# A change to a kernel

A Trainium2 kernel in Tile for eight cores. Each change is traced through the code before it is run; then its result is given, and at the end why.

## The inputs

From the reference program:

~~~python
kernel_name = 'mk_macaron_d1_jaxref_r4_499d14'
~~~

The reference program's inputs, by name, type and shape, before any split over the cores:

~~~text
L0_attn_x: bfloat16 [16, 512, 256]
L0_attn_norm_w: bfloat16 [256]
L0_attn_norm_b: bfloat16 [256]
L0_attn_Win: bfloat16 [256, 1024]
L0_attn_conv_w: bfloat16 [512, 1, 4]
L0_attn_conv_b: bfloat16 [512]
L0_attn_dt_w: bfloat16 [512, 512]
L0_attn_dt_b: bfloat16 [512]
L0_attn_A_log: bfloat16 [512, 64]
L0_attn_D: bfloat16 [512]
L0_attn_Bp: bfloat16 [512, 64]
L0_attn_Cp: bfloat16 [512, 64]
L0_attn_Wout: bfloat16 [512, 256]
L0_ffn_kernel: bfloat16 [256, 256]
L0_ffn_bias: bfloat16 [256]
L0_ffn_a: bfloat16 [256, 16]
L0_ffn_b: bfloat16 [16, 256]
~~~

## The kernel

This version passes the check below. Parts that the changes do not touch are left out, as marked.

~~~python
from contextlib import ExitStack
from concourse import bass, mybir
BF = mybir.dt.bfloat16
F32 = mybir.dt.float32
I32 = mybir.dt.int32
ALU = mybir.AluOpType
AF = mybir.ActivationFunctionType
ET = mybir.EngineType
AX = mybir.AxisListType
P = 128
NB = 2
T = 512
NT = NB * T
DM = 256
DI = 512
NS = 64
# ... lines 17 to 24 stand in the diff
MAGIC = 12582912.0
HALF = (slice(0, 64), slice(64, 128))
def input_shard_spec():
    return {"L0_attn_x": (("core_a", "core_b", "hbm"), None, None)}
def kernel(tc, ins, outs):
    nc = tc.nc
    V, S, G, PE = nc.vector, nc.scalar, nc.gpsimd, nc.tensor
    x = ins["L0_attn_x"]
    w = {k[len("L0_attn_"):] if k.startswith("L0_attn_") else k[len("L0_"):]: v for k, v in ins.items()}
    out = outs[0]
    with ExitStack() as top:
        cp = top.enter_context(tc.sbuf_pool(name="const", bufs=1))
# ... lines 37 to 43 stand in the diff
        weff = cp.tile([P, 2, DM], BF, name="weff")
        hbias = cp.tile([1, DM], BF, name="hbias")
        wout = cp.tile([P, 4, DM], BF, name="wout")
        x1 = cp.tile([P, NJ, DM], F32, name="x1")
        szT = cp.tile([P, 4, NT], BF, name="szT")
        xsDT = cp.tile([P, 4, NT], BF, name="xsDT")
        uts = [cp.tile([P, DI], BF, name=f"u{j}") for j in range(NJ)]
        bct = cp.tile([P, NJ, 2 * NS], BF, name="bct")
# ... lines 52 to 58 stand in the diff
                            pattern=[[step, n]], channel_multiplier=cm)
        ep = top.enter_context(tc.sbuf_pool(name="decay", bufs=2))
        dp = top.enter_context(tc.sbuf_pool(name="dd", bufs=2))
        bp = top.enter_context(tc.sbuf_pool(name="bwin", bufs=3))
        cbp = top.enter_context(tc.sbuf_pool(name="cbd", bufs=2))
        bwin, dds, es, ys, cbds = {}, {}, {}, {}, {}
        def prep_half(hb, eng):
            j, hh = divmod(hb, 2)
            bw = bp.tile([P, 32, 64], BF, name="bw")
            eng.tensor_tensor(bw[:], id64[:, hh * 32:hh * 32 + 32].unsqueeze(2).to_broadcast([P, 32, 64]),
                              bct[:, j, 0:NS].unsqueeze(1).to_broadcast([P, 32, 64]), ALU.mult)
            bwin[hb] = bw
        def prep_cw(hb, eng):
            hh = hb % 2
            flat = cw[hh][:].rearrange("p a b -> p (a b)")
            dst = bass.AP(flat.tensor, flat.offset + 32 * hh, [list(flat.ap[0]), [65, 32]])
            eng.tensor_copy(dst, ct[:, hb * 32:hb * 32 + 32])
        def prep_cb(j, eng):
# ... lines 77 to 100 stand in the diff
                psM = pre.enter_context(tc.psum_pool(name="psM", bufs=4))
                xa = [pp.tile([P, 4, DM], BF, name=f"xa{jh}") for jh in range(2)]
                def load_x(jh):
                    for b in range(NB):
                        nc.sync.dma_start(out=xa[jh][HALF[b]],
                                          in_=x[b, jh * 256:(jh + 1) * 256].rearrange("(j t) m -> t j m", t=64))
                kw = pp.tile([P, 2, DM], BF, name="kw")
                S.dma_start(out=kw[:], in_=w["ffn_kernel"][:, :].rearrange("(k p) f -> p k f", p=P))
                load_x(0)
                la = pp.tile([P, 2, 16], BF, name="la")
                S.dma_start(out=la[:], in_=w["ffn_a"][:, :].rearrange("(k p) f -> p k f", p=P))
                lb = pp.tile([16, DM], BF, name="lb")
                S.dma_start(out=lb[:], in_=w["ffn_b"][:, :])
                bias_raw = pp.tile([1, DM], BF, name="bias_raw")
                S.dma_start(out=bias_raw[:], in_=w["ffn_bias"][:].unsqueeze(0))
                win = pp.tile([P, 2, 2 * DI], BF, name="win")
                winr = w["Win"][:, :].rearrange("(k p) f -> p k f", p=P)
                nc.sync.dma_start(out=win[:, :, 0:DI], in_=winr[:, :, 0:DI])
                load_x(1)
                al = pp.tile([P, 8, NS], BF, name="al")
                for h in range(2):
                    S.dma_start(out=al[HALF[h]], in_=w["A_log"][:, :].rearrange("(k p) f -> p k f", p=64))
                vr = pp.tile([16, P], BF, name="vr")
                for i, nm in enumerate(("conv_b", "dt_b", "D")):
                    nc.sync.dma_start(out=vr[4 * i:4 * i + 4, :], in_=w[nm][:].rearrange("(k p) -> k p", p=P))
                nc.sync.dma_start(out=vr[12:14, :], in_=w["norm_w"][:].rearrange("(k p) -> k p", p=P))
                nc.sync.dma_start(out=vr[14:16, :], in_=w["norm_b"][:].rearrange("(k p) -> k p", p=P))
                cvr = pp.tile([4, P * 4], BF, name="cvr")
                nc.sync.dma_start(out=cvr[:], in_=w["conv_w"][:, 0, :].rearrange("(k p) f -> k (p f)", p=P))
                dtw = pp.tile([P, 4, DI], BF, name="dtw")
                nc.sync.dma_start(out=dtw[:], in_=w["dt_w"][:, :].rearrange("(k p) f -> p k f", p=P))
                bcw = pp.tile([P, 4, 2 * NS], BF, name="bcw")
                nc.sync.dma_start(out=bcw[:, :, 0:NS], in_=w["Bp"][:, :].rearrange("(k p) f -> p k f", p=P))
# ... lines 134 to 193 stand in the diff
                def ln1_apply(jh):
                    pt = psT.tile([P, 1024], BF, name="pt")
                    for jj in range(4):
                        j = jh * 4 + jj
                        V.tensor_scalar(xn[jh][:, jj, :], xa[jh][:, jj, :], mv[:, j, 0:1], rs[:, j:j + 1], ALU.subtract, ALU.mult)
                        for k in range(2):
                            PE.transpose(pt[:, (k * 4 + jj) * P:(k * 4 + jj + 1) * P], xn[jh][:, jj, k * P:(k + 1) * P], ident[:])
                    S.activation(xnT[jh][:], pt[:].rearrange("p (k j c) -> p k j c", k=2, j=4), AF.Copy)
# ... lines 202 to 255 stand in the diff
                        V.tensor_scalar(xn[jh][:, jj, :], x1[:, j, :], mv2[:, j, 0:1], rs2[:, j:j + 1], ALU.subtract, ALU.mult)
                        for k in range(2):
# ... lines 258 to 288 stand in the diff
                        for k in range(2):
                            PE.matmul(pm[:], lhsT=win[:, k, d * P:(d + 1) * P], rhs=hT[jh][:, k, :], start=(k == 0), stop=(k == 1))
                        dst = xp[jh][:, d, :, 3:259].rearrange("p b (j t) -> p j b t", t=64)
                        if d % 2 == 0:
                            V.tensor_copy(dst, split_b(pm[:]))
                        else:
                            S.activation(dst, split_b(pm[:]), AF.Copy)
                    if jh == 0:
                        G.tensor_copy(xp[1][:, :, :, 0:3], xp[0][:, :, :, 256:259])
                def conv(jh):
                    for d in range(4):
                        pm = psM.tile([P, 512], F32, name="pm")
                        for k in range(4):
                            PE.matmul(pm[:], lhsT=dg[:, d, k, :],
                                      rhs=xp[jh][:, d, :, k:k + 256].rearrange("p b (j t) -> p j b t", t=64),
                                      start=(k == 0), stop=(k == 3))
                        S.activation(xsT[:, d, tok(jh)], pm[:], AF.Silu, bias=vv[:, d:d + 1])
                def dtproj(jh):
                    for d in range(4):
                        pm = psM.tile([P, 512], F32, name="pm")
# ... lines 309 to 327 stand in the diff
                        j = jh * 4 + jj
                        for k in range(4):
                            PE.matmul(pm[:, jj * P:(jj + 1) * P], lhsT=xsT[:, k, j * P:(j + 1) * P], rhs=bcw[:, k, :],
                                      start=(k == 0), stop=(k == 3))
                    V.tensor_copy(bct[:, jh * 4:jh * 4 + 4, :], pm[:].rearrange("p (j f) -> p j f", j=4))
                    pm = psM.tile([P, 512], F32, name="pm")
                    for b in range(NB):
                        for k in range(4):
# ... lines 336 to 377 stand in the diff
                yp = scan.enter_context(tc.psum_pool(name="y", bufs=2))
                def outer(t, p):
                    h = hp.tile([P, 512], F32, name="h")
                    n = PIECES[p]
                    for s in range(2):
                        PE.matmul(h[HALF[s], :n], lhsT=bwin[t // 32][HALF[s], t % 32, :],
                                  rhs=uts[t // 64][HALF[s], OFFS[p]:OFFS[p + 1]],
                                  start=True, stop=(t == 0), skip_group_check=True)
                    return h
                def ymm(t, g):
                    j = t // 64
                    if t % 64 == 0:
                        ys[j] = yp.tile([P, DI], F32, name="y")
                        for s in range(2):
                            PE.matmul(ys[j][HALF[1 - s], :], lhsT=cbds[j][HALF[s], :], rhs=uts[j][HALF[s], :],
                                      start=True, stop=False, skip_group_check=True)
                    if g is not None:
                        for s in range(2):
                            PE.matmul(ys[j][HALF[1 - s], :], lhsT=cw[(t // 32) % 2][HALF[s], t % 32, :], rhs=g[HALF[s], :],
                                      start=False, stop=(t % 64 == 63), skip_group_check=True)
                    if t % 64 == 63:
                        S.activation(uts[j][:], ys[j][:], AF.Copy)
# ... lines 400 to 408 stand in the diff
                        g = gp.tile([P, DI], BF, name="g")
                        for p in range(3):
                            n = PIECES[p]
                            V.tensor_tensor(g[:, OFFS[p]:OFFS[p + 1]], hs[p][:, :n], es[k][:, r, OFFS[p]:OFFS[p + 1]], ALU.mult)
                            if t < T - 1:
                                h = nxt
                                for s in range(2):
                                    PE.matmul(h[HALF[s], :n], lhsT=id64[HALF[s], :], rhs=g[HALF[s], OFFS[p]:OFFS[p + 1]],
                                              start=False, stop=True, skip_group_check=True)
                                hs[p] = h
                                tn, pn = (t, p + 1) if p < 2 else (t + 1, 0)
                                if tn < T - 1:
# ... lines 421 to 433 stand in the diff
                        if t >= T - TB + 2 and t < T - TB + 10:
                            d = t - (T - TB + 2)
                            S.activation(szT[:, d // 2, (d % 2) * 512:(d % 2 + 1) * 512], szT[:, d // 2, (d % 2) * 512:(d % 2 + 1) * 512], AF.Silu)
                        gprev = g
                    ymm(T - 1, gprev)
        with ExitStack() as post:
            qp = post.enter_context(tc.sbuf_pool(name="post", bufs=4))
            qs = post.enter_context(tc.sbuf_pool(name="posts", bufs=1))
            psA = post.enter_context(tc.psum_pool(name="psA", bufs=2))
            psB = post.enter_context(tc.psum_pool(name="psB", bufs=2))
            psC = post.enter_context(tc.psum_pool(name="psC", bufs=2))
            psD = post.enter_context(tc.psum_pool(name="psD", bufs=2))
            SEND = ((0, 1), (2, 3), (4, 5), (6,), (7,))
            mine = [qs.tile([P, len(js), DM], BF, name=f"mine{i}") for i, js in enumerate(SEND)]
            every = [qs.tile([P, 8, len(js) * DM], BF, name=f"every{i}") for i, js in enumerate(SEND)]
            yas, obs, x2s, x2ns, mvs = {}, {}, {}, {}, {}
            def s_gate(j):
                ya = psA.tile([P, 4, P], F32, name="ya")
                for d in range(4):
                    PE.matmul(ya[:, d, :], lhsT=uts[j][:, d * P:(d + 1) * P], rhs=perm[:], start=True, stop=False)
                    PE.matmul(ya[:, d, :], lhsT=ident[:], rhs=xsDT[:, d, j * P:(j + 1) * P], start=False, stop=True)
                yg = qp.tile([P, 4, P], BF, name="yg")
                V.tensor_tensor(yg[:], ya[:], szT[:, :, j * P:(j + 1) * P], ALU.mult)
                ob = psB.tile([P, DM], F32, name="ob")
                for d in range(4):
                    PE.matmul(ob[:], lhsT=yg[:, d, :], rhs=wout[:, d, :], start=(d == 0), stop=(d == 3))
                obs[j] = ob
            def s_norm(j):
                x2 = qp.tile([P, DM], F32, name="x2")
                V.tensor_add(x2[:], obs[j][:], x1[:, j, :])
                st3 = qp.tile([P, 6], F32, name="st3")
                mv3 = qp.tile([P, 2], F32, name="mv3")
                rs3 = qp.tile([P, 1], F32, name="rs3")
                V.bn_stats(st3[:], x2[:])
                V.bn_aggr(mv3[:], st3[:])
                V.tensor_scalar(rs3[:], mv3[:, 1:2], EPS, None, ALU.add)
                G.tensor_tensor(rs3[:], rs3[:], negh[:, 0:1], ALU.pow)
                x2s[j] = x2
                mvs[j] = (mv3, rs3)
# ... lines 473 to 479 stand in the diff
                x2T = qp.tile([P, 2, P], BF, name="x2T")
                S.activation(x2T[:], pt[:], AF.Copy)
                pf = psD.tile([P, DM], F32, name="pf")
                PE.matmul(pf[:], lhsT=ones[:], rhs=hbias[:], start=True, stop=False)
                for k in range(2):
                    PE.matmul(pf[:], lhsT=x2T[:, k, :], rhs=weff[:, k, :], start=False, stop=(k == 1))
                yas[j] = pf
            def s_out(j):
                i = next(i for i, js in enumerate(SEND) if j in js)
                V.tensor_add(mine[i][:, j - SEND[i][0], :], yas[j][:], x2s[j][:])
                return i if j == SEND[i][-1] else None
            with tc.collective(replica_groups=[list(range(8))], shared_outs=[e[:] for e in every], sems=len(SEND)) as cc:
                sent = []
                def send(i):
                    cc.remote_dma_broadcast_einops(every[i][:], mine[i][:].rearrange("p j f -> p (j f)"), remote_sem=cc.sems[i],
                                                   repeat="R p f -> S p R f")
                def receive(i):
                    cc.wait_inc(cc.sems[i], 16, acquire=[every[i][:]])
                    for jj, j in enumerate(SEND[i]):
                        for b in range(NB):
                            eng = nc.sync if b == 0 else S
                            eng.dma_start(out=out[b::2, j * 64:(j + 1) * 64, :].rearrange("r t m -> t r m"),
                                          in_=every[i][HALF[b], :, jj * DM:(jj + 1) * DM])
                for step in range(NJ + 3):
                    if 3 <= step:
                        i = s_out(step - 3)
                        if i is not None:
                            send(i)
                    if 2 <= step < NJ + 2:
                        s_ffn(step - 2)
                    if 1 <= step < NJ + 1:
                        s_norm(step - 1)
                    if step < NJ:
# ... lines 513 to 515 left out
~~~

## The check

Each version is built for the chip and then run in the instruction-level simulator with its race detector on. The run must end, and the outputs must be finite and agree with the reference within bounds. A version can fail by a data race, a semaphore race, a deadlock, NaN or inf, wrong values, a read of memory that it has not written, or a refusal by the build. The simulator fills memory that was never written with NaN and refuses most reads of bytes that still belong to an earlier tile. Tile gives a tile its slot at its first write; tiles of one tag take their slots in the order in which the code first writes them, while other ready work may be reordered; a deadlock over slots is found when the kernel is built.

## Change 1, to the kernel above

~~~diff
--- before.py
+++ after.py
@@ -17,8 +17,11 @@
 NJ = 8
 TB = 32
 NBLK = T // TB
-SL = 512 // TB
-NQ = 64 // SL
+BLOCKS = [(0, 8), (8, 8), (16, 16)] + [(t0, TB) for t0 in range(TB, T, TB)]
+LENS = (8, 16, 32)
+NQ = {n: n // 8 for n in LENS}
+UNITS = [(bi, i) for bi, (_, n) in enumerate(BLOCKS) for i in range(n)]
+LEAD = 16
 PIECES = (171, 171, 170)
 OFFS = (0, 171, 342, 512)
 EPS = 1e-5
@@ -37,7 +40,7 @@
         ident = cp.tile([P, P], BF, name="ident")
         id64 = cp.tile([P, 64], BF, name="id64")
         perm = cp.tile([P, P], BF, name="perm")
-        mask16 = cp.tile([P, SL], BF, name="mask16")
+        mask16 = cp.tile([P, 512 // TB], BF, name="mask16")
         negh = cp.tile([P, NJ], F32, name="negh")
         V.memset(negh[:], -0.5)
         ones = cp.tile([1, P], BF, name="ones")
@@ -52,7 +55,8 @@
         cb = cp.tile([P, NJ], F32, name="cb")
         ct = cp.tile([P, T], BF, name="ct")
         dtS = cp.tile([P, 8, T], BF, name="dtS")
-        aw = cp.tile([P, 8, NQ, NS], BF, name="aw")
+        aw = {TB: cp.tile([P, 8, NQ[TB], NS], BF, name="aw")}
+        masks = {}
         cw = [cp.tile([P, 32, 64], BF, name=f"cw{h}") for h in range(2)]
         def diag_from(dst, n, base, cm, step):
             G.affine_select(out=dst, in_=dst, compare_op=ALU.not_equal, fill=1.0, base=base,
@@ -77,24 +81,31 @@
             c = cbp.tile([P, 64], BF, name="cbd")
             eng.tensor_scalar(c[:], id64[:], cb[:, j:j + 1], None, ALU.mult)
             cbds[j] = c
-        def prep_dd(k, engs):
-            dd = dp.tile([P, 8, SL, TB], BF, name="dd")
+        def prep_dd(bi, engs):
+            t0, n = BLOCKS[bi]
+            c = 512 // n
+            dd = dp.tile([P, 8, 512], BF, name="dd")
             for e in range(8):
-                engs[e].tensor_tensor(dd[:, e], mask16[:].unsqueeze(2).to_broadcast([P, SL, TB]),
-                                      dtS[:, e, k * TB:(k + 1) * TB].unsqueeze(1).to_broadcast([P, SL, TB]), ALU.mult)
-            dds[k] = dd
+                m = masks[n][:].rearrange("p (c t) -> p c t", t=n) if n in masks else mask16[:].unsqueeze(2).to_broadcast([P, c, n])
+                engs[e].tensor_tensor(dd[:, e].rearrange("p (c t) -> p c t", t=n), m,
+                                      dtS[:, e, t0:t0 + n].unsqueeze(1).to_broadcast([P, c, n]), ALU.mult)
+            dds[bi] = dd
         with ExitStack() as work:
             ap = work.enter_context(tc.psum_pool(name="a", bufs=2))
-            def decay_unit(k, i):
-                if i == 0:
+            def decay_unit(bi, i):
+                t0, n = BLOCKS[bi]
+                c = 512 // n
+                k = t0 // TB
+                if t0 % TB == 0 and i == 0:
                     es[k] = ep.tile([P, TB, DI], BF, name="E")
-                e, q = divmod(i, NQ)
-                a = ap.tile([P, SL, TB], F32, name="a")
+                e, q = divmod(i, NQ[n])
+                a = ap.tile([P, 512], F32, name="a")
                 for s in range(2):
-                    PE.matmul(a[HALF[s]], lhsT=aw[HALF[1 - s], e, q, :], rhs=dds[k][HALF[1 - s], e],
+                    PE.matmul(a[HALF[s]], lhsT=aw[n][HALF[1 - s], e, q, :], rhs=dds[bi][HALF[1 - s], e],
                               start=True, stop=True, skip_group_check=True)
-                d0 = e * 64 + q * SL
-                S.activation(es[k][:, :, d0:d0 + SL].rearrange("p t d -> p d t"), a[:], AF.Exp)
+                d0 = e * 64 + q * c
+                S.activation(es[k][:, t0 % TB:t0 % TB + n, d0:d0 + c].rearrange("p t d -> p d t"),
+                             a[:].rearrange("p (d t) -> p d t", t=n), AF.Exp)
             with ExitStack() as pre:
                 pp = pre.enter_context(tc.sbuf_pool(name="pre", bufs=1))
                 psT = pre.enter_context(tc.psum_pool(name="psT", bufs=2))
@@ -134,60 +145,48 @@
                 nc.sync.dma_start(out=bcw[:, :, NS:2 * NS], in_=w["Cp"][:, :].rearrange("(k p) f -> p k f", p=P))
                 nc.sync.dma_start(out=win[:, :, DI:2 * DI], in_=winr[:, :, DI:2 * DI])
                 nc.sync.dma_start(out=wout[:], in_=w["Wout"][:, :].rearrange("(k p) f -> p k f", p=P))
-                G.memset(ident[:], 0.0)
-                diag_from(ident[:], P, 0, 1, -1)
-                G.memset(id64[:], 0.0)
-                diag_from(id64[:], 64, 0, 1, -1)
-                diag_from(id64[:], 64, -64, 1, -1)
-                G.memset(perm[:], 0.0)
-                diag_from(perm[:], P, -64, 1, -1)
-                diag_from(perm[:], P, 64, 1, -1)
-                V.memset(ones[:], 1.0)
-                for h in range(2):
-                    V.memset(cw[h][:], 0.0)
-                V.tensor_add(mask16[:], id64[:, 0:SL], id64[:, SL:2 * SL])
-                for q in range(2, NQ):
-                    V.tensor_add(mask16[:], mask16[:], id64[:, q * SL:(q + 1) * SL])
-                mq = pp.tile([P, NQ], F32, name="mq")
-                V.tensor_reduce(out=mq[:], in_=id64[:].rearrange("p (q r) -> p q r", r=SL), axis=AX.X, op=ALU.add)
-                kf = pp.tile([P, 2 * DM], F32, name="kf")
-                S.activation(kf[:], kw[:].rearrange("p k f -> p (k f)"), AF.Copy)
+                vv = pp.tile([P, 32], F32, name="vv")
                 am = pp.tile([P, 1], F32, name="am")
-                V.tensor_reduce(out=am[:], in_=kw[:].rearrange("p k f -> p (k f)"), axis=AX.X, op=ALU.max,
-                                apply_absolute_value=True)
                 amb = pp.tile([P, 1], BF, name="amb")
-                V.tensor_copy(amb[:], am[:])
-                pt = psT.tile([P, 1024], BF, name="pt")
-                PE.transpose(pt[0:1, 0:P], amb[:], ident[:])
                 g1 = pp.tile([1, 1], F32, name="g1")
-                V.reduce_max(out=g1[:], in_=pt[0:1, 0:P], axis=AX.X)
                 g1b = pp.tile([1, 1], BF, name="g1b")
-                V.tensor_copy(g1b[:], g1[:])
-                pm = psM.tile([P, 512], F32, name="pm")
-                PE.matmul(pm[:, 0:1], lhsT=ones[:], rhs=g1b[:], start=True, stop=True)
                 laT = pp.tile([16, 2, P], BF, name="laT")
-                pt = psT.tile([P, 1024], BF, name="pt")
-                for k in range(2):
-                    PE.transpose(pt[0:16, k * P:(k + 1) * P], la[:, k, :], ident[:])
-                S.activation(laT[:], pt[0:16, 0:2 * P].rearrange("p (k f) -> p k f", k=2), AF.Copy)
-                pl = psM.tile([P, 512], F32, name="pm")
-                for k in range(2):
-                    PE.matmul(pl[:, k * DM:(k + 1) * DM], lhsT=laT[:, k, :], rhs=lb[:], start=True, stop=True)
                 sc = pp.tile([P, 8], F32, name="sc")
                 mx, s0, shi, slo, inv, nh, nl, rr = (sc[:, i:i + 1] for i in range(8))
+                qc = pp.tile([P, 2 * DM], F32, name="qc")
+                qd = pp.tile([P, 2 * DM], F32, name="qd")
+                mq = {n: pp.tile([P, NQ[n]], F32, name=f"mq{n}") for n in (16, 32)}
+                aw[8] = pp.tile([P, 8, 1, NS], BF, name="aw8")
+                aw[16] = pp.tile([P, 8, 2, NS], BF, name="aw16")
+                masks[8] = pp.tile([P, 512], BF, name="m8")
+                masks[16] = pp.tile([P, 512], BF, name="m16")
+                warm = pp.tile([P, 1], F32, name="warm")
                 st = pp.tile([P, NJ, 6], F32, name="st")
                 mv = pp.tile([P, NJ, 2], F32, name="mv")
                 rs = pp.tile([P, NJ], F32, name="rs")
                 xn = [pp.tile([P, 4, DM], BF, name=f"xn{jh}") for jh in range(2)]
                 xnT = [pp.tile([P, 2, 4, P], BF, name=f"xnT{jh}") for jh in range(2)]
+                hT = [t[:].rearrange("p k j c -> p k (j c)") for t in xnT]
                 st2 = pp.tile([P, NJ, 6], F32, name="st2")
                 mv2 = pp.tile([P, NJ, 2], F32, name="mv2")
                 rs2 = pp.tile([P, NJ], F32, name="rs2")
-                hT = [t[:].rearrange("p k j c -> p k (j c)") for t in xnT]
-                def ln1_stats(jh):
-                    for j in range(jh * 4, jh * 4 + 4):
-                        V.bn_stats(st[:, j, :], xa[jh][:, j % 4, :])
+                dg = pp.tile([P, 4, 4, P], BF, name="dg")
+                xp = [pp.tile([P, 4, NB, 259], BF, name=f"xp{jh}") for jh in range(2)]
+                xsT = xsDT
+                dtT = [pp.tile([P, 4, 512], BF, name=f"dtT{jh}") for jh in range(2)]
+                af = dtT[1][:].rearrange("p d t -> p (d t)")[:, 0:1024].bitcast(F32).rearrange("p (k s) -> p k s", k=8)
+                bcp = qc[:].rearrange("p (j s) -> p j s", j=NJ)
+                kwf = kw[:].rearrange("p k f -> p (k f)")
+                def tok(jh):
+                    return slice(jh * 512, (jh + 1) * 512)
+                def split_b(ap):
+                    return ap.rearrange("p (j b t) -> p j b t", b=NB, t=64)
+                def ln1_stats(jh, jjs):
+                    for jj in jjs:
+                        j = jh * 4 + jj
+                        V.bn_stats(st[:, j, :], xa[jh][:, jj, :])
                         V.bn_aggr(mv[:, j, :], st[:, j, :])
+                def ln1_rs(jh):
                     r = slice(jh * 4, jh * 4 + 4)
                     V.tensor_scalar(rs[:, r], mv[:, r, 1], EPS, None, ALU.add)
                     G.tensor_tensor(rs[:, r], rs[:, r], negh[:, r], ALU.pow)
@@ -202,54 +201,27 @@
                 def split(hi, lo, src):
                     V.tensor_single_scalar(hi.bitcast(I32), src.bitcast(I32), -4096, ALU.bitwise_and)
                     V.tensor_sub(lo, src, hi)
-                V.tensor_copy(mx, pm[:, 0:1])
-                V.tensor_scalar(s0, mx, 1.0 / 7.0, None, ALU.mult)
-                split(shi, slo, s0)
-                V.scalar_tensor_tensor(rr, shi, -7.0, mx, ALU.mult, ALU.add)
-                V.scalar_tensor_tensor(rr, slo, -7.0, rr, ALU.mult, ALU.add)
-                V.scalar_tensor_tensor(s0, rr, 1.0 / 7.0, s0, ALU.mult, ALU.add)
-                V.reciprocal(inv, s0)
-                split(shi, slo, s0)
-                V.tensor_scalar(nh, shi, -1.0, None, ALU.mult)
-                V.tensor_scalar(nl, slo, -1.0, None, ALU.mult)
-                qc = pp.tile([P, 2 * DM], F32, name="qc")
-                qd = pp.tile([P, 2 * DM], F32, name="qd")
-                ln1_stats(0)
-                V.tensor_scalar(qc[:], kf[:], inv, -0.5, ALU.mult, ALU.add)
-                V.tensor_scalar(qc[:], qc[:], MAGIC, MAGIC, ALU.add, ALU.subtract)
-                V.tensor_scalar(qc[:], qc[:], 0.5, None, ALU.add)
-                ln1_apply(0)
-                V.scalar_tensor_tensor(qd[:], qc[:], nh, kf[:], ALU.mult, ALU.add)
-                V.scalar_tensor_tensor(qd[:], qc[:], nl, qd[:], ALU.mult, ALU.add)
-                V.scalar_tensor_tensor(qd[:], qd[:], inv, qc[:], ALU.mult, ALU.add)
-                V.tensor_scalar(qd[:], qd[:], MAGIC, MAGIC, ALU.add, ALU.subtract)
-                V.tensor_scalar(qd[:], qd[:], -8.0, 7.0, ALU.max, ALU.min)
-                V.scalar_tensor_tensor(qd[:], qd[:], s0, pl[:], ALU.mult, ALU.add)
-                V.tensor_scalar(weff[:].rearrange("p k f -> p (k f)"), qd[:], 0.5, None, ALU.mult)
-                V.tensor_scalar(hbias[:], bias_raw[:], 0.5, None, ALU.mult)
-                def ffn1(jh):
-                    pms = []
-                    for jp in range(2):
-                        pm = psM.tile([P, 512], F32, name="pm")
-                        pms.append(pm)
-                        for i in range(2):
-                            jj = jp * 2 + i
-                            o = pm[:, i * DM:(i + 1) * DM]
-                            PE.matmul(o, lhsT=ident[:], rhs=xa[jh][:, jj, :], start=True, stop=False)
-                            PE.matmul(o, lhsT=ones[:], rhs=hbias[:], start=False, stop=False)
-                            for k in range(2):
-                                PE.matmul(o, lhsT=xnT[jh][:, k, jj, :], rhs=weff[:, k, :], start=False, stop=(k == 1))
-                        j = jh * 4 + jp * 2
-                        S.activation(x1[:, j:j + 2, :], pm[:].rearrange("p (j f) -> p j f", j=2), AF.Copy)
-                    return pms
-                def ln2(jh, pms):
-                    for jj in range(4):
-                        j = jh * 4 + jj
+                def ffn1(jh, jp):
+                    pm = psM.tile([P, 512], F32, name="pm")
+                    for i in range(2):
+                        jj = jp * 2 + i
+                        o = pm[:, i * DM:(i + 1) * DM]
+                        PE.matmul(o, lhsT=ident[:], rhs=xa[jh][:, jj, :], start=True, stop=False)
+                        PE.matmul(o, lhsT=ones[:], rhs=hbias[:], start=False, stop=False)
+                        for k in range(2):
+                            PE.matmul(o, lhsT=xnT[jh][:, k, jj, :], rhs=weff[:, k, :], start=False, stop=(k == 1))
+                    j = jh * 4 + jp * 2
+                    S.activation(x1[:, j:j + 2, :], pm[:].rearrange("p (j f) -> p j f", j=2), AF.Copy)
+                def ln2_stats(jh, jp):
+                    j0 = jh * 4 + jp * 2
+                    for j in range(j0, j0 + 2):
                         V.bn_stats(st2[:, j, :], x1[:, j, :])
+                    for j in range(j0, j0 + 2):
                         V.bn_aggr(mv2[:, j, :], st2[:, j, :])
-                    r = slice(jh * 4, jh * 4 + 4)
+                    r = slice(j0, j0 + 2)
                     V.tensor_scalar(rs2[:, r], mv2[:, r, 1], 1.0 + EPS, EPS * EPS, ALU.mult, ALU.add)
                     G.tensor_tensor(rs2[:, r], rs2[:, r], negh[:, r], ALU.pow)
+                def ln2_apply(jh):
                     pt = psT.tile([P, 1024], BF, name="pt")
                     for jj in range(4):
                         j = jh * 4 + jj
@@ -258,31 +230,6 @@
                             PE.transpose(pt[:, (k * 4 + jj) * P:(k * 4 + jj + 1) * P], xn[jh][:, jj, k * P:(k + 1) * P], ident[:])
                     S.activation(hT[jh][:, 0, :], pt[:, 0:512], AF.Identity, scale=vv[:, 12:13], bias=vv[:, 14:15])
                     V.tensor_scalar(hT[jh][:, 1, :], pt[:, 512:1024], vv[:, 13:14], vv[:, 15:16], ALU.mult, ALU.add)
-                pms0 = ffn1(0)
-                pt = psT.tile([P, 1024], BF, name="pt")
-                PE.transpose(pt[:, 0:16], vr[:], ident[0:16, 0:16])
-                for f in range(4):
-                    PE.transpose(pt[:, 16 + 4 * f:20 + 4 * f], cvr[:].rearrange("k (p f) -> k p f", f=4)[:, :, f], ident[0:4, 0:4])
-                vv = pp.tile([P, 32], F32, name="vv")
-                V.tensor_copy(vv[:], pt[:, 0:32])
-                ln1_stats(1)
-                ln1_apply(1)
-                ln2(0, pms0)
-                pms1 = ffn1(1)
-                dg = pp.tile([P, 4, 4, P], BF, name="dg")
-                for d in range(4):
-                    for k in range(4):
-                        V.tensor_scalar(dg[:, d, k, :], ident[:], vv[:, 16 + 4 * k + d:17 + 4 * k + d], None, ALU.mult)
-                af = kf[:].rearrange("p (k s) -> p k s", k=8)
-                S.activation(af, al[:], AF.Exp)
-                xp = [pp.tile([P, 4, NB, 259], BF, name=f"xp{jh}") for jh in range(2)]
-                V.memset(xp[0][:, :, :, 0:3], 0.0)
-                xsT = xsDT
-                dtT = [pp.tile([P, 4, 512], BF, name=f"dtT{jh}") for jh in range(2)]
-                def tok(jh):
-                    return slice(jh * 512, (jh + 1) * 512)
-                def split_b(ap):
-                    return ap.rearrange("p (j b t) -> p j b t", b=NB, t=64)
                 def inproj(jh):
                     for d in range(4):
                         pm = psM.tile([P, 512], F32, name="pm")
@@ -309,19 +256,22 @@
                         for k in range(4):
                             PE.matmul(pm[:], lhsT=dtw[:, k, d * P:(d + 1) * P], rhs=xsT[:, k, tok(jh)], start=(k == 0), stop=(k == 3))
                         S.activation(dtT[jh][:, d, :], pm[:], AF.Softplus, bias=vv[:, 4 + d:5 + d])
-                def dt_by_state(jh):
+                def dt_by_state(jh, eng):
                     for b in range(NB):
                         for g in range(2):
-                            V.tensor_copy(dtS[HALF[1 - b], g::2, jh * 256:(jh + 1) * 256].rearrange("p d (j t) -> p d j t", t=64),
-                                          dtT[jh][HALF[g], :, :].rearrange("p d (j b t) -> p d j b t", b=NB, t=64)[:, :, :, b, :])
-                def make_u(jh):
+                            eng.tensor_copy(dtS[HALF[1 - b], g::2, jh * 256:(jh + 1) * 256].rearrange("p d (j t) -> p d j t", t=64),
+                                            dtT[jh][HALF[g], :, :].rearrange("p d (j b t) -> p d j b t", b=NB, t=64)[:, :, :, b, :])
+                def make_u(jh, jj, eng):
+                    c = slice(jj * P, (jj + 1) * P)
+                    eng.tensor_tensor(dtT[jh][:, :, c], dtT[jh][:, :, c], xsT[:, :, jh * 512 + jj * P:jh * 512 + (jj + 1) * P], ALU.mult)
+                def u_by_token(jh, jj, on_act):
+                    pt = psT.tile([P, 1024], BF, name="pt")
                     for d in range(4):
-                        V.tensor_mul(dtT[jh][:, d, :], dtT[jh][:, d, :], xsT[:, d, tok(jh)])
-                    for j in range(jh * 4, jh * 4 + 4):
-                        pt = psT.tile([P, 1024], BF, name="pt")
-                        for d in range(4):
-                            PE.transpose(pt[:, d * P:(d + 1) * P], dtT[jh][:, d, (j % 4) * P:(j % 4 + 1) * P], ident[:])
-                        V.tensor_copy(uts[j][:], pt[:, 0:DI])
+                        PE.transpose(pt[:, d * P:(d + 1) * P], dtT[jh][:, d, jj * P:(jj + 1) * P], ident[:])
+                    if on_act:
+                        S.activation(uts[jh * 4 + jj][:], pt[:, 0:DI], AF.Copy)
+                    else:
+                        V.tensor_copy(uts[jh * 4 + jj][:], pt[:, 0:DI])
                 def make_bc(jh):
                     pm = psM.tile([P, 512], F32, name="pm")
                     for jj in range(4):
@@ -336,42 +286,143 @@
                             PE.matmul(pm[HALF[b], 0:256], lhsT=bcw[:, k, NS:2 * NS], rhs=split_b(xsT[:, k, tok(jh)])[:, :, b, :],
                                       start=(k == 0), stop=(k == 3))
                     V.tensor_copy(ct[:, jh * 256:(jh + 1) * 256], pm[:, 0:256])
-                inproj(0)
-                ln2(1, pms1)
-                conv(0)
-                inproj(1)
-                conv(1)
-                for q in range(NQ):
-                    V.tensor_scalar(aw[:, :, q, :], af, mq[:, q:q + 1], -1.0, ALU.mult, ALU.mult)
-                dtproj(0)
-                dt_by_state(0)
-                prep_dd(0, [V, V, V, V, V, V, G, G])
-                dtproj(1)
-                for i in range(8):
-                    decay_unit(0, i)
-                make_bc(0)
-                make_u(0)
-                prep_half(0, V)
-                prep_cw(0, G)
-                for i in range(8, 20):
-                    decay_unit(0, i)
-                make_bc(1)
-                bcp = qc[:].rearrange("p (j s) -> p j s", j=NJ)
-                V.tensor_mul(bcp, bct[:, :, 0:NS], bct[:, :, NS:2 * NS])
-                V.tensor_reduce(out=cb[:], in_=bcp, axis=AX.X, op=ALU.add)
-                prep_cb(0, V)
-                dt_by_state(1)
-                make_u(1)
-                for jh in range(2):
+                def make_cb(jh):
+                    js = slice(jh * 4, jh * 4 + 4)
+                    V.tensor_mul(bcp[:, js], bct[:, js, 0:NS], bct[:, js, NS:2 * NS])
+                    V.tensor_reduce(out=cb[:, js], in_=bcp[:, js], axis=AX.X, op=ALU.add)
+                def zproj(jh, d):
+                    pm = psM.tile([P, 512], F32, name="pm")
+                    for k in range(2):
+                        PE.matmul(pm[:], lhsT=win[:, k, DI + d * P:DI + (d + 1) * P], rhs=hT[jh][:, k, :], start=(k == 0), stop=(k == 1))
+                    if d % 2:
+                        V.tensor_copy(szT[:, d, tok(jh)], pm[:])
+                    else:
+                        S.activation(szT[:, d, tok(jh)], pm[:], AF.Copy)
+                with tc.manual_schedule(engines={ET.PE, ET.DVE, ET.Activation, ET.Pool}):
+                    V.memset(ones[:], 1.0)
+                    V.memset(xp[0][:, :, :, 0:3], 0.0)
+                    V.memset(warm[:], 0.0)
+                    G.memset(ident[:], 0.0)
+                    diag_from(ident[:], P, 0, 1, -1)
+                    G.memset(id64[:], 0.0)
+                    diag_from(id64[:], 64, 0, 1, -1)
+                    diag_from(id64[:], 64, -64, 1, -1)
+                    V.tensor_reduce(out=am[:], in_=kwf, axis=AX.X, op=ALU.max, apply_absolute_value=True)
+                    V.tensor_copy(amb[:], am[:])
+                    pt = psT.tile([P, 1024], BF, name="pt")
+                    PE.transpose(pt[0:1, 0:P], amb[:], ident[:])
+                    ln1_stats(0, (0, 1))
+                    V.reduce_max(out=g1[:], in_=pt[0:1, 0:P], axis=AX.X)
+                    V.tensor_copy(g1b[:], g1[:])
+                    pm = psM.tile([P, 512], F32, name="pm")
+                    PE.matmul(pm[:, 0:1], lhsT=ones[:], rhs=g1b[:], start=True, stop=True)
+                    ln1_stats(0, (2, 3))
+                    ln1_rs(0)
+                    pt = psT.tile([P, 1024], BF, name="pt")
+                    for k in range(2):
+                        PE.transpose(pt[0:16, k * P:(k + 1) * P], la[:, k, :], ident[:])
+                    S.activation(laT[:], pt[0:16, 0:2 * P].rearrange("p (k f) -> p k f", k=2), AF.Copy, scale=0.5)
+                    pl = psM.tile([P, 512], F32, name="pm")
+                    for k in range(2):
+                        PE.matmul(pl[:, k * DM:(k + 1) * DM], lhsT=laT[:, k, :], rhs=lb[:], start=True, stop=True)
+                    V.tensor_copy(mx, pm[:, 0:1])
+                    V.tensor_scalar(s0, mx, 1.0 / 7.0, None, ALU.mult)
+                    split(shi, slo, s0)
+                    V.scalar_tensor_tensor(rr, shi, -7.0, mx, ALU.mult, ALU.add)
+                    V.scalar_tensor_tensor(rr, slo, -7.0, rr, ALU.mult, ALU.add)
+                    V.scalar_tensor_tensor(s0, rr, 1.0 / 7.0, s0, ALU.mult, ALU.add)
+                    V.reciprocal(inv, s0)
+                    V.tensor_scalar(qc[:], kwf, inv, -0.5, ALU.mult, ALU.add)
+                    ln1_apply(0)
+                    split(shi, slo, s0)
+                    V.tensor_scalar(nh, shi, -1.0, None, ALU.mult)
+                    V.tensor_scalar(nl, slo, -1.0, None, ALU.mult)
+                    V.tensor_scalar(rr, s0, 0.5, None, ALU.mult)
+                    V.tensor_scalar(qc[:], qc[:], MAGIC, MAGIC, ALU.add, ALU.subtract)
+                    V.tensor_scalar(qc[:], qc[:], 0.5, None, ALU.add)
+                    V.scalar_tensor_tensor(qd[:], qc[:], nh, kwf, ALU.mult, ALU.add)
+                    V.scalar_tensor_tensor(qd[:], qc[:], nl, qd[:], ALU.mult, ALU.add)
+                    V.scalar_tensor_tensor(qd[:], qd[:], inv, qc[:], ALU.mult, ALU.add)
+                    V.tensor_scalar(qd[:], qd[:], MAGIC, MAGIC, ALU.add, ALU.subtract)
+                    V.tensor_scalar(qd[:], qd[:], -8.0, 7.0, ALU.max, ALU.min)
+                    V.scalar_tensor_tensor(weff[:].rearrange("p k f -> p (k f)"), qd[:], rr, pl[:], ALU.mult, ALU.add)
+                    pt = psT.tile([P, 1024], BF, name="pt")
+                    PE.transpose(pt[:, 0:16], vr[:], ident[0:16, 0:16])
+                    for f in range(4):
+                        PE.transpose(pt[:, 16 + 4 * f:20 + 4 * f], cvr[:].rearrange("k (p f) -> k p f", f=4)[:, :, f], ident[0:4, 0:4])
+                    S.activation(hbias[:], bias_raw[:], AF.Copy, scale=0.5)
+                    S.activation(vv[:], pt[:, 0:32], AF.Copy)
+                    S.activation(af, al[:], AF.Exp)
+                    S.activation(warm[:], warm[:], AF.Silu)
                     for d in range(4):
-                        pm = psM.tile([P, 512], F32, name="pm")
-                        for k in range(2):
-                            PE.matmul(pm[:], lhsT=win[:, k, DI + d * P:DI + (d + 1) * P], rhs=hT[jh][:, k, :], start=(k == 0), stop=(k == 1))
-                        V.tensor_copy(szT[:, d, tok(jh)], pm[:])
-                for d in range(4):
-                    V.tensor_scalar(xsT[:, d, :], xsT[:, d, :], vv[:, 8 + d:9 + d], None, ALU.mult)
-                for i in range(20, 8 * NQ):
-                    decay_unit(0, i)
+                        for k in range(4):
+                            S.activation(dg[:, d, k, :], ident[:], AF.Copy, scale=vv[:, 16 + 4 * k + d:17 + 4 * k + d])
+                    G.memset(perm[:], 0.0)
+                    diag_from(perm[:], P, -64, 1, -1)
+                    diag_from(perm[:], P, 64, 1, -1)
+                    ffn1(0, 0)
+                    ffn1(0, 1)
+                    ln1_stats(1, (0, 1, 2, 3))
+                    ln1_rs(1)
+                    ln2_stats(0, 0)
+                    ln2_stats(0, 1)
+                    ln1_apply(1)
+                    ln2_apply(0)
+                    ffn1(1, 0)
+                    ffn1(1, 1)
+                    for h in range(2):
+                        G.memset(cw[h][:], 0.0)
+                    inproj(0)
+                    ln2_stats(1, 0)
+                    ln2_stats(1, 1)
+                    ln2_apply(1)
+                    conv(0)
+                    inproj(1)
+                    conv(1)
+                    V.tensor_add(mask16[:], id64[:, 0:16], id64[:, 16:32])
+                    for q in range(2, 4):
+                        V.tensor_add(mask16[:], mask16[:], id64[:, q * 16:(q + 1) * 16])
+                    for n in (16, 32):
+                        V.tensor_reduce(out=mq[n][:], in_=id64[:].rearrange("p (q r) -> p q r", r=512 // n), axis=AX.X, op=ALU.add)
+                        for q in range(NQ[n]):
+                            V.tensor_scalar(aw[n][:, :, q, :], af, mq[n][:, q:q + 1], -1.0, ALU.mult, ALU.mult)
+                    V.tensor_scalar(aw[8][:, :, 0, :], af, -1.0, None, ALU.mult)
+                    G.tensor_copy(masks[8][:].rearrange("p (c t) -> p c t", t=8), id64[:].unsqueeze(2).to_broadcast([P, 64, 8]))
+                    G.tensor_tensor(masks[16][:].rearrange("p (c t) -> p c t", t=16), id64[:, 0:32].unsqueeze(2).to_broadcast([P, 32, 16]),
+                                    id64[:, 32:64].unsqueeze(2).to_broadcast([P, 32, 16]), ALU.add)
+                    dtproj(0)
+                    dt_by_state(0, V)
+                    prep_dd(0, [V] * 8)
+                    dtproj(1)
+                    for bi, i in UNITS[:8]:
+                        decay_unit(bi, i)
+                    make_bc(0)
+                    make_u(0, 0, V)
+                    prep_half(0, G)
+                    prep_cw(0, V)
+                    prep_dd(1, [V] * 8)
+                    u_by_token(0, 0, False)
+                    make_cb(0)
+                    prep_cb(0, V)
+                    for bi, i in UNITS[8:LEAD]:
+                        decay_unit(bi, i)
+                    prep_dd(2, [V] * 8)
+                    dt_by_state(1, G)
+                    for jj in range(1, 4):
+                        make_u(0, jj, G)
+                    for jj in range(1, 4):
+                        u_by_token(0, jj, jj == 2)
+                    make_bc(1)
+                    make_cb(1)
+                    for jj in range(4):
+                        make_u(1, jj, V)
+                    for jj in range(4):
+                        u_by_token(1, jj, jj % 2)
+                    for jh in range(2):
+                        for d in range(4):
+                            zproj(jh, d)
+                    for d in range(4):
+                        V.tensor_scalar(xsT[:, d, :], xsT[:, d, :], vv[:, 8 + d:9 + d], None, ALU.mult)
             with ExitStack() as scan:
                 gp = scan.enter_context(tc.sbuf_pool(name="g", bufs=4))
                 hp = scan.enter_context(tc.psum_pool(name="h", bufs=4))
@@ -400,9 +451,9 @@
                 with tc.manual_schedule(engines={ET.PE, ET.DVE, ET.Activation, ET.Pool}):
                     hs = [outer(0, p) for p in range(3)]
                     nxt = outer(1, 0)
-                    prep_dd(1, [G] * 8)
-                    decay_unit(1, 0)
+                    prep_dd(3, [G] * 8)
                     prep_half(1, G)
+                    made = LEAD
                     gprev = None
                     for t in range(1, T):
                         k, r = divmod(t, TB)
@@ -421,13 +472,16 @@
                                     nxt = outer(tn, pn)
                             if p == 0:
                                 ymm(t - 1, gprev)
-                            if p == 1 and k + 1 < NBLK:
-                                decay_unit(k + 1, r)
+                            if p == 1:
+                                goal = min(2 * TB, LEAD + (3 * t + 1) // 2) if t < TB else min(len(UNITS), TB + t + 1)
+                                while made < goal:
+                                    decay_unit(*UNITS[made])
+                                    made += 1
                         if r == 2 and k + 1 < NBLK:
                             prep_cw(k + 1, G)
                         if r == 2:
                             if k + 2 < NBLK:
-                                prep_dd(k + 2, [G] * 8)
+                                prep_dd(k + 4, [G] * 8)
                                 prep_half(k + 2, G)
                                 if k % 2 == 0:
                                     prep_cb((k + 2) // 2, G)
@@ -473,7 +527,9 @@
             def s_ffn(j):
                 mv3, rs3 = mvs[j]
                 x2n = qp.tile([P, DM], BF, name="x2n")
-                V.tensor_scalar(x2n[:], x2s[j][:], mv3[:, 0:1], rs3[:], ALU.subtract, ALU.mult)
+                nm3 = qp.tile([P, 1], F32, name="nm3")
+                V.scalar_tensor_tensor(nm3[:], mv3[:, 0:1], -1.0, rs3[:], ALU.mult, ALU.mult)
+                S.activation(x2n[:], x2s[j][:], AF.Identity, bias=nm3[:], scale=rs3[:])
                 pt = psC.tile([P, 2, P], BF, name="ptc")
                 for k in range(2):
                     PE.transpose(pt[:, k, :], x2n[:, k * P:(k + 1) * P], ident[:])
~~~

### Trace

1. The diff, hunk by hunk.
 - Constants: `BLOCKS`, `LENS`, a dict `NQ`, `UNITS`, `LEAD = 16`.
 - `mask16` keeps 16 columns. `aw` becomes a dict with only the TB entry in `cp`; `masks` is new.
 - `prep_dd` and `decay_unit` go by block (tags "dd", "E", "a").
 - Setup: `kf` goes, `af` moves into `dtT[1]`, and `aw[8]`, `aw[16]`, `masks[8]` and `masks[16]` come from `pp`.
 - `ffn1`, `ln2`, `make_u` and others are split up.
 - The setup runs under `manual_schedule` (tags "pt" 2, "pm" 4).
 - Scan: `prep_dd(3)`, `made`, `goal`, `prep_dd(k + 4)`.
 - Tail: `nm3`, and `x2n` on ScalarE.

2. Block arithmetic. `BLOCKS` is (0,8), (8,8), (16,16), (32,32), ..., (480,32), and `len(UNITS)` is 8+8+16+15*32 = 512. For n=8, NQ is 1, so 8 units cover e = 0..7 with c = 64. For n=16, NQ is 2 and c = 32; for n=32, NQ is 4 and c = 16. `masks[16]` sums the two 32-column halves of `id64`, and `mq[16]` marks the half, so the product selects one d. `a` is 512 fp32, one bank. The indexing closes.

3. Is each E row written before its read? Setup makes units 0..15, which are rows 0..15. At t=1 the goal is 16+2 = 18. At t=11 it is 16+17 = 33, so rows 16..31 are complete before t=16. At t=31 it is 16+47 = 63, one short of 64. Unit 63 has e=7, q=3 and writes columns 496:512 of `es[1]`. At t=32 pieces 0 and 1 read columns below 342, then p==1 raises the goal to 65 and unit 63 precedes piece 2's read. From there the goal is t+33, and at t=63 it is 96, which finishes block 64..95. This closes.

4. E slots (2). `es[2]` starts at unit 64, at t=32 after the last read of `es[0]` at t=31. `es[3]` starts at unit 96, at t=64, after the last read of `es[1]` at t=63. They close.

5. dd slots (2). `prep_dd(2)` follows the eight units of dd0, and `prep_dd(3)` follows those of dd1. At t=2 `prep_dd(4)` on GpSimd needs dd2's slot, and dd2 is read until unit 31 at t=11. Does anything before t=11 need GpSimd work behind it? Behind it come `prep_half(2)`, `prep_cb(1)` and, at t=34, `prep_cw`. None is read before t=32, and `prep_half(1)` and `prep_cw(1)` come earlier. GpSimd waits without a cycle. At t=34, dd5 takes dd3's slot after unit 63. This closes.

6. PSUM tags in setup. Each "pt" is read before the second following "pt" is written. The first "pm" is read by `V.tensor_copy(mx, ...)` with only `pl` allocated after it, and `pl` is read at `weff` before another "pm". Program order is consistent, so there is no cycle here.

7. Values. `rr` becomes 0.5*s0 after its last use in the s0 chain, and `laT` is halved, so `weff` is half the old sum. `hbias` is halved on ScalarE. `nm3` is -mean*rs, so `Identity` gives (x-mean)*rs. `af` takes 1024 bf16 of `dtT[1]`, i.e. 512 fp32 = 8*64; all `aw` entries read it before `dtproj(1)` writes there. `dt_by_state(1, G)` precedes `make_u(1, ...)`. `dg` uses `AF.Copy` with a per-partition scale; the Trainium skill says an ACTIVATE takes pointer scale operands.

8. Space per partition.
 - Const: 960+1024+512+2048+32768+2048+32+1024+8192+4096+8192 = 60896.
 - E 65536, dd 16384, bw 12288, cbd 256: running total 155360.
 - pre: loads 17728, `qc`/`qd` 4096, `aw8`/`aw16`/masks 5120, `xn`/`xnT` 8192, `dg` 4096, `xp` 8320, `dtT` 8192, small ones about 1472: 57216.
 - Total about 212576, against 208 KiB = 212992, the usable size that the Trainium skill's SBUF page gives as approximate. It fits narrowly.

9. Lifetime of the new tables. `aw[16] = pp.tile([P, 8, 2, NS], BF, name="aw16")` belongs to `pp`, entered on `pre`. `with ExitStack() as scan` stands at the level of `with ExitStack() as pre`, so `pre` is closed before the scan. The setup ends with `UNITS[8:LEAD]`, i.e. units 8..15, all using `aw[8]`. Units 16..31 use `lhsT=aw[n][HALF[1 - s], e, q, :]` with n = 16 and are issued in the scan at t = 1..11. So `aw[16]` is read by TensorE after its pool has closed. `masks[8]`, `masks[16]` and `aw[8]` are not read there, and `prep_dd(3)` onward uses `mask16` from `cp`.

10. What follows? The scan opens `gp` where `pre` stood. A tile's release depends on all its accessors, so `aw[16]` is released only after unit 31 at t=11. The first `g` is written by VectorE at t=1. If its space waits for the closed pool to be wholly free, VectorE's write waits on TensorE's unit 31; in TensorE's fixed order that stands behind t=1's `PE.matmul(... rhs=g ...)`, which needs that `g`. That is a cycle. If only overlapping bytes count, `g` (4 KiB) lies over `xa0` and `xa1` (4 KiB), laid out in order, and nothing is overwritten. If the pool's bytes are simply given up at the close, the read is of released memory. The printed lines do not decide among these.

11. Weighing. Indexing, slots, values and space close. The one fault is the read of `aw[16]` beyond its pool, met from t=1. The likeliest outcome is a slot cycle with `g` under the fixed orders, found at build; a refused read is next, and survival is possible if the bytes stay untouched.

Verdict before the run: it deadlocks (chance of passing: 40 in 100).

### Result

The version deadlocked.

~~~text
concourse.bass_interp.DeadlockException: Deadlock detected!
Tile dd_938 (needed by I-939, InstTensorTensor from kernel.py::90) is waiting for a slot of tag 'dd' (without tag= or offset=, a tile's tag is its name) of pool 'dd' (bufs=2); all of that tag's slots are held by dd_716, dd_871.
If the tiles on a line above must be live at the same time, raise bufs= for their tag or give some of them another tag.
Core 0, ins I-847, BassTilePoolBoundary (release boundary of pool pre) from kernel.py::109 deadlocked waiting for instruction I-1075, InstMatmult from kernel.py::104 to complete in instruction I-847
Core 0, ins I-847, BassTilePoolBoundary (release boundary of pool pre) from kernel.py::109 deadlocked waiting for instruction I-1050, InstMatmult from kernel.py::104 to complete in instruction I-847
Core 0, ins I-847, BassTilePoolBoundary (release boundary of pool pre) from concourse/kernels
~~~

## Trying a fix

Steps 9 and 10 found this. I-847, the release boundary of pool pre, waits on TensorE matmuls I-1050 and I-1075, which read `aw[16]`. The waiting dd_938 is the fourth `prep_dd`'s tile; dd_716 and dd_871 are blocks 2 and 3. `aw[16]` must outlive `pre`, so it belongs in `cp`.

~~~diff
--- before.py
+++ after.py
@@ -56,5 +56,6 @@
         ct = cp.tile([P, T], BF, name="ct")
         dtS = cp.tile([P, 8, T], BF, name="dtS")
-        aw = {TB: cp.tile([P, 8, NQ[TB], NS], BF, name="aw")}
+        aw = {TB: cp.tile([P, 8, NQ[TB], NS], BF, name="aw"),
+              16: cp.tile([P, 8, NQ[16], NS], BF, name="aw16")}
         masks = {}
         cw = [cp.tile([P, 32, 64], BF, name=f"cw{h}") for h in range(2)]
@@ -158,5 +159,4 @@
                 mq = {n: pp.tile([P, NQ[n]], F32, name=f"mq{n}") for n in (16, 32)}
                 aw[8] = pp.tile([P, 8, 1, NS], BF, name="aw8")
-                aw[16] = pp.tile([P, 8, 2, NS], BF, name="aw16")
                 masks[8] = pp.tile([P, 512], BF, name="m8")
                 masks[16] = pp.tile([P, 512], BF, name="m16")
~~~

No tile of `pre` is then used in the scan, so its boundary waits on setup work alone and `g` can follow. Units 16 to 31 finish at t = 11 and free block 2's slot. The 2048 bytes move from `pre` to `cp`: the setup total stays 212576, and the scan and the tail have room. What remains is a hidden fault in values or ordering, since the deadlocked run compared no output. Chance of passing: 86 in 100.

The patched version passed the check.

The run confirms that with `aw16` in `cp` the check passes, so the patch cures the fault for the check; it was not run on a chip. It gives up no overlap and no part of the change; `cp` holds 2048 bytes more through scan and tail. The cause's "the fourth `prep_dd`'s tile" is wrong: dd_938 belongs to the fifth call, `prep_dd(k + 4)` at t = 2, which is block 4.

## Why change 1 failed

A pool's release boundary waits for every access to its tiles, including those that the code writes after the pool has closed. The rule comes from the message read with the code. Under `manual_schedule` the engines keep the written order, so such an access can stand behind work that the boundary itself holds back. Here that work is VectorE's first write of `g` and the TensorE matmul at t = 1 that reads it; both come before units 16 to 31 are done. The printed lines name the boundary and the matmuls that it waits for, but not `g`: that `g` waits for the boundary is inferred from the code and from the pass of the patched version. Before the change `aw` came from `cp`, so the scan's reads of it did not hold `pre`.

On a chip. The build stops while the instructions are being ordered, so no program exists and nothing reaches a chip.

The trace in hindsight. Steps 9 and 10 decided it: they place `aw[16]` in `pre`, find its reads at t = 1 to 11, and name the cycle over the closed pool. Step 10 left open what the close of the pool does; the message settles that a release boundary of pool `pre` waits for the late reads.

Step 5 is right about the `dd` slots in themselves, since the patched version keeps the same `dd` order. It takes for granted that units 16 to 31 run; in the failing build they do not, so the message lists a `dd` tile waiting.

To carry over. When a change leaves part of a setup loop to a later phase, check that every tile the moved units use belongs to a pool still open there. Under a manual schedule, an access after the pool's close can make its release boundary wait for work queued behind it.
